# A change to a kernel

A Trainium2 kernel in raw Bass. Each change is traced through the code before it is run; then its result is given, and at the end why.

## The inputs

From the reference program:

~~~python
kernel_name = 'mk_adj_resnorm_d2_adj_r2_95c6bc'
_drawn_inputs = setup_inputs
def setup_inputs(seed: int=0):
    np.random.seed(seed)
    _w = jnp.asarray
    def _rec_inputs():
        import jax
        import jax.numpy as jnp
        _gk = jax.random.key(seed)
        x = -0.0002928 + 1 * jax.random.normal(jax.random.fold_in(_gk, 1), (2048, 512), jnp.float32)
        _a = jax.random.bernoulli(jax.random.fold_in(_gk, 2), 0.00390625, (2048, 2048))
        _a = jnp.logical_or(_a, jnp.swapaxes(_a, -1, -2))
        _a = jnp.logical_or(_a, jnp.eye(2048, dtype=bool))
        _af = _a.astype(jnp.float32)
        adj = _af
        return (x, adj)
    x, adj = _rec_inputs()
    def _L0_gnn_setup():
        import jax, jax.numpy as jnp
        import numpy as np
        N = 2048
        D_IN = 512
        H = 16
        DH = D_IN // H
        ALPHA = 0.2
        MASK_VAL = -65500.0
        key = jax.random.key(seed)
        ks = jax.random.split(key, 7)
        x = jax.random.normal(ks[0], (N, D_IN), dtype=jnp.float32)
        adj = jax.random.randint(ks[1], (N, N), 0, 2).astype(jnp.float32)
        s = 1.0 / np.sqrt(D_IN)
        W_seq = jax.random.normal(ks[2], (D_IN, D_IN), dtype=jnp.float32) * s
        a1 = jax.random.normal(ks[3], (DH,), dtype=jnp.float32) / np.sqrt(DH)
        a2 = jax.random.normal(ks[4], (DH,), dtype=jnp.float32) / np.sqrt(DH)
        W_out = jax.random.normal(ks[5], (D_IN, D_IN), dtype=jnp.float32) * s
        b_out = jax.random.normal(ks[6], (D_IN,), dtype=jnp.float32) * 0.01
        return {'x': x, 'adj': adj, 'W_seq': W_seq, 'a1': a1, 'a2': a2, 'W_out': W_out, 'b_out': b_out}
    _L0_gnn_all = _L0_gnn_setup()
    _L0_gnn_in = {k: v for k, v in _L0_gnn_all.items() if k in ('W_seq', 'a1', 'a2', 'W_out', 'b_out')}
    del _L0_gnn_all
    def _L1_gnn_setup():
        import jax, jax.numpy as jnp
        import numpy as np
        N = 4096
        D = 512
        def adjacent_mat(adj):
            adj = adj + jnp.eye(adj.shape[0], dtype=adj.dtype)
            deg = jnp.sum(adj, axis=1)
            dinv = jnp.where(deg > 0, deg ** (-0.5), 0.0).astype(adj.dtype)
            return dinv[:, None] * adj * dinv[None, :]
        key = jax.random.key(seed)
        k1, k2 = jax.random.split(key)
        x = jax.random.normal(k1, (N, D), dtype=jnp.float32)
        Coefficient2 = 1e-08 * jnp.ones((N, N), dtype=jnp.float32)
        A = jax.random.uniform(k2, (N, N), dtype=jnp.float32)
        return {'x': x, 'Coefficient2': Coefficient2, 'A': A}
    _L1_gnn_all = _L1_gnn_setup()
    _L1_gnn_in = {k: v for k, v in _L1_gnn_all.items() if k in ()}
    del _L1_gnn_all
    return {'x': x, 'adj': adj, 'L0_gnn_W_seq': _L0_gnn_in['W_seq'], 'L0_gnn_a1': _L0_gnn_in['a1'], 'L0_gnn_a2': _L0_gnn_in['a2'], 'L0_gnn_W_out': _L0_gnn_in['W_out'], 'L0_gnn_b_out': _L0_gnn_in['b_out']}
def setup_inputs(seed=0):
    import zlib
    import numpy as np
    out = dict(_drawn_inputs(seed))
    spreads = {}
    factors = {}
    for name, (base, spread) in spreads.items():
        noise = np.random.default_rng([zlib.crc32(name.encode()), seed]).standard_normal(out[name].shape)
        drawn = base * np.exp(spread * noise) if base else spread * noise
        out[name] = jnp.asarray(drawn.astype(out[name].dtype))
    for name, factor in factors.items():
        out[name] = (out[name] * factor).astype(out[name].dtype)
    return out
~~~

## The kernel

This version passes the check below. Parts that the changes do not touch are left out, as marked.

~~~python
from contextlib import ExitStack
import concourse.bass as bass
from concourse import mybir
F32 = mybir.dt.float32
F16 = mybir.dt.float16
BF16 = mybir.dt.bfloat16
ALU = mybir.AluOpType
ACT = mybir.ActivationFunctionType
AX = mybir.AxisListType
RMAX = bass.bass_isa.ReduceOp.max
P = 128
N, D, H = 2048, 512, 16
DH = D // H
T = N // P
KC = D // P
ALPHA = 0.2
EPS = 1e-5
STEP = float(2 ** 30)
TOP = float(2 ** 14)
VC = DH + 1
PAIR = 2 * VC
SPLIT = 2 * PAIR
WH = D // 2 + H
GROUP = 2
NG = T // GROUP
SLOTS = 4
T_SCALE = 2.0 ** 8
W_SCALE = 2.0 ** 5
HALF = T // 2
AR = 4
VECTOR_STEPS = (1, 3, 5)
VALUES_AT, LOW_AT, FINISH_AT = 1, 5, (3, 4, 6, 7)
TAKE_AT, HIGH_AT = 2, 4
def bank_of(i):
    return (i // 3, i % 3 * SPLIT) if i < 12 else (4 + (i - 12) // 2, (i - 12) % 2 * SPLIT)
def first_in_bank(i):
    return bank_of(i)[1] == 0
def gat_gcn_kernel(nc, x_d, adj_d, wseq_d, a1_d, a2_d, wout_d, bout_d, out_d):
    ctx = ExitStack()
    with ctx:
        def sb(name, shape, dt):
            return ctx.enter_context(nc.sbuf_tensor(name, shape, dt))
        def sem(name):
            return ctx.enter_context(nc.semaphore(name))
        s1_d = nc.dram_tensor("s1_rows", [H, N], F32, kind="Internal").ap()
        adjT = sb("adjT", [P, T, N], F16)
        hid = sb("hid", [P, T * D], F32)
        seq = sb("seq", [P, T * D], F32)
# ... lines 49 to 53 left out
        rho = sb("rho", [P, H, T], F32)
        big_s2 = sb("big_s2", [P, H, T], F32)
        rowsum = sb("rowsum", [P, T], F32)
        colsum = sb("colsum", [P, T], F32)
        dinv = sb("dinv", [P, 3, T], F32)
        stat = sb("stat", [P, 2, H], F32)
        gstat = sb("gstat", [P, 2, H], F32)
        mv = sb("mv", [P, T, 2], F32)
        mv_one = sb("mv_one", [P, 2, 2], F32)
        bst = sb("bst", [P, 2, 6], F32)
        tiny = sb("tiny", [P, 2, T], F32)
        std = sb("std", [P, 2], F32)
        rden = sb("rden", [P, T], F32)
        seq_t = seq[:, :].rearrange("p (t n) -> p t n", t=T)
        seq_h = seq[:, :].rearrange("p (t h d) -> p t h d", t=T, h=H)
# ... lines 69 to 75 left out
        q_row = hid[:, 5248:5504].rearrange("p (h t) -> p h t", h=H)
        q_hi = hid[:, 5504:5760].rearrange("p (h t) -> p h t", h=H)
        avec = hid[:, 5760:5824].rearrange("p (e d) -> p e d", e=2)
        wtmp = [hid[:, 5824:7872], area1[:, 6144:8192]]
        a_in = area1[:, 0:4096].rearrange("p (u n) -> p u n", u=2)
        a16 = area1[:, 4096:6144].bitcast(F16).rearrange("p (u n) -> p u n", u=2)
        s1row = area2[0:H, 8320:8320 + N]
# ... lines 83 to 88 left out
        wout = seq[:, 0:2048].rearrange("p (c n) -> p c n", c=KC)
        x_res = seq[:, 2048:3072].rearrange("p (u n) -> p u n", u=2)
        bout = seq[:, 3072:3584]
        junk = seq[:, 3584:4608].bitcast(F16)
        h_in = area2[:, 6144:7168].rearrange("p (u n) -> p u n", u=2)
        hT = area2[:, 7168:8192].rearrange("p (u c n) -> p u c n", u=2, c=KC)
        pre = area2[:, 8192:9216].rearrange("p (u n) -> p u n", u=2)
        expm = area2[:, 9216:10240].rearrange("p (u n) -> p u n", u=2)
        rows = area1[:, :].rearrange("p (t n) -> p t n", t=T)
        t_split = hid[:, :].bitcast(F16).rearrange("p (s t n) -> p s t n", s=2, t=T)
        w_split = seq[:, :].bitcast(F16).rearrange("p (s t n) -> p s t n", s=2, t=T)
        a_half = area2[:, 0:4096].rearrange("p (u n) -> p u n", u=AR)
        s_ring = area2[:, 4096:6144].bitcast(F16).rearrange("p (u n) -> p u n", u=AR)
        psum = ctx.enter_context(nc.psum_tensor("psum", [P, 8, 512], F32))
        psum16 = psum[:, :, :].bitcast(F16)
        names = """ident_ready a12_loaded wseq_loaded w_a2 wa_ready x_transposed xT_ready
            a_cast a_transposed adj_evac_v adj_evac_s seq_mm seq_evac s2_stats stats_reduced tables_in
            tables_exp s1_transposed s1_copied s1_stored col_done
            val_ready high_ready low_ready rhs_ready step_s mask_ready pe_group sums_ready bout_loaded wout_loaded
            hid_ready h_copied h_transposed hT_ready proj_done pre_ready exp_done row_ready var_ready std_ready
            t_high t_ready x_norm s_ready w_high w_ready y_ready y_used out_done stored v_chain""".split()
        S = {n: sem(n) for n in names}
        x_loaded = [sem(f"x_loaded{u}") for u in range(2)]
        a_loaded = [sem(f"a_loaded{u}") for u in range(2)]
# ... lines 113 to 118 left out
        def w_head(e):
            return w_all[:, :, e, 0:D // 2].rearrange("p c (h d) -> p c h d", d=DH)
        def a_head(a):
            return avec[:, a:a + 1, :].unsqueeze(1).to_broadcast([P, KC, H // 2, DH])
        def fold_view(a, e):
            return wtmp[a].rearrange("p (e c h d) -> p e c h d", e=2, c=KC, d=DH)[:, e]
        block = ctx.enter_context(nc.Block())
        def u_count(h, u):
            return 8 * h + (16 - 8 * u)
        def pass_loops(g):
            return ((HALF * g, True), (HALF * (1 - g), False))
        @block.sync
        def _(sp):
            for c in range(KC):
                sp.dma_start(w_all[:, c, :, 0:D // 2], wseq_d[c * P:(c + 1) * P, :].rearrange("p (e n) -> p e n", e=2)
                             ).then_inc(S["wseq_loaded"], 16)
            for a, d in enumerate((a1_d, a2_d)):
                sp.dma_start(avec[:, a, :], d.rearrange("(o n) -> o n", o=1).to_broadcast([P, DH])
                             ).then_inc(S["a12_loaded"], 16)
            def load(t, u, again):
                if again is not None:
                    sp.wait_ge(S["x_transposed"], again)
                sp.dma_start(x_in[:, u, :], x_t[:, t, :]).then_inc(x_loaded[u], 16)
                if again is not None:
                    sp.wait_ge(S["a_cast"], again)
                sp.dma_start(a_in[:, u, :], adj_t[:, t, :]).then_inc(a_loaded[u], 16)
            for u in range(2):
                load(u, u, None)
            with sp.Fori(1, T // 2) as p:
                for u in range(2):
                    load(2 * p + u, u, 2 * p + u - 1)
            sp.wait_ge(S["s1_copied"], 1)
            sp.dma_start(s1_d, s1row).then_inc(S["s1_stored"], 16)
            sp.wait_ge(S["s1_stored"], 16)
            def spread(h, u):
                sp.dma_start(s1b[:, u, :], s1_d[bass.ds(h, 1), :].to_broadcast([P, N])).then_inc(s1b_loaded[u], 16)
            spread(0, 0)
            spread(1, 1)
            with sp.Fori(1, H // 2) as p:
                for u in range(2):
                    sp.wait_ge(S["mask_ready"], NG * (2 * p + u - 1))
                    spread(2 * p + u, u)
            sp.wait_ge(S["rhs_ready"], H)
            sp.dma_start(wout, wout_d.rearrange("(c p) n -> p c n", p=P)).then_inc(S["wout_loaded"], 16)
            sp.dma_start(bout, bout_d.rearrange("(o n) -> o n", o=1).to_broadcast([P, D])
                         ).then_inc(S["bout_loaded"], 16)
            for u in range(2):
                sp.dma_start(x_res[:, u, :], x_t[:, u, :]).then_inc(xr_loaded[u], 16)
            sp.wait_ge(S["mask_ready"], NG * H)
            for u in range(AR):
                sp.dma_start(a_half[:, u, :], adj_t[:, u, 0:1024]).then_inc(ah_loaded[u], 16)
            with sp.Fori(1, T // 2) as p:
                for u in range(2):
                    sp.wait_ge(S["row_ready"], 2 * p + u - 1)
                    sp.dma_start(x_res[:, u, :], x_t[:, 2 * p + u, :]).then_inc(xr_loaded[u], 16)
            done = AR
            for g in range(2):
                for first, _ in pass_loops(g):
                    skip = 1 if done == AR and g == 0 and first == 0 else 0
                    with sp.Fori(skip, HALF // AR) as p:
                        for u in range(AR):
                            sp.wait_ge(S["s_ready"], AR * p + u + 1 + (done - AR) - AR * skip)
                            sp.dma_start(a_half[:, u, :],
                                         adj_t[:, AR * p + (first + u), 1024 * g:1024 * g + 1024]
                                         ).then_inc(ah_loaded[u], 16)
                    done += HALF - AR * skip
            with sp.Fori(0, T) as t:
                sp.wait_ge(S["out_done"], t + 1)
                sp.dma_start(out_t[:, t, :], rows[:, t, :]).then_inc(S["stored"], 16)
            sp.wait_ge(S["stored"], 16 * T)
        @block.gpsimd
        def _(pool):
            pool.memset(ident[:, :], 0.0).then_inc(S["ident_ready"], 1)
            pool.wait_ge(S["ident_ready"], 1)
            pool.affine_select(out=ident[:, :], in_=ident[:, :], compare_op=ALU.not_equal, fill=1.0,
                               base=0, pattern=[[-1, P]], channel_multiplier=1).then_inc(S["ident_ready"], 1)
            pool.wait_ge(S["ident_ready"], 2)
            pool.tensor_copy(ident16[:, :], ident[:, :]).then_inc(S["ident_ready"], 1)
            pool.wait_ge(S["wseq_loaded"], 16 * KC)
            pool.wait_ge(S["a12_loaded"], 32)
            for e in range(2):
                ins = pool.tensor_tensor(fold_view(1, e), w_head(e), a_head(1), ALU.mult)
            ins.then_inc(S["w_a2"], 1)
            pool.wait_ge(S["s2_stats"], 1)
            pool.partition_all_reduce(gstat[:, :, :].rearrange("p a h -> p (a h)"),
                                      stat[:, :, :].rearrange("p a h -> p (a h)"), P, RMAX
                                      ).then_inc(S["stats_reduced"], 1)
        @block.scalar
        def _(act):
            def cast(t, u, reused, count):
                act.wait_ge(a_loaded[u], 16 * count)
                if reused is not None:
                    act.wait_ge(S["a_transposed"], reused)
                act.activation(a16[:, u, :], a_in[:, u, :], ACT.Copy,
                               accum_out=rowsum[:, bass.ds(t, 1)]).then_inc(S["a_cast"], 1)
            def evacuate(t, u):
                act.wait_ge(S["x_transposed"], t + 1)
# ... lines 216 to 237 left out
            def high(h, u):
                act.wait_ge(S["val_ready"], h + 1)
                if type(h) is not int or h >= 2:
                    act.wait_ge(S["pe_group"], NG * (h - 1))
                act.activation(rhs[:, u, :, 0:3:2, 0:VC], val, ACT.Copy).then_inc(S["high_ready"], 1)
# ... lines 243 to 279 left out
            take_sums(H - 1)
            def copy_h(t, u):
                if type(t) is not int or t >= 2:
                    act.wait_ge(S["h_transposed"], t - 1)
                act.activation(h_in[:, u, :], hid[:, bass.ts(t, D)], ACT.Copy).then_inc(S["h_copied"], 1)
            def copy_hT(t, u):
                act.wait_ge(S["h_transposed"], t + 1)
                if type(t) is not int or t >= 2:
                    act.wait_ge(S["proj_done"], t - 1)
                act.activation(hT[:, u, :, :].rearrange("p c n -> p (c n)"), psum[:, 6 + u, :], ACT.Copy
                               ).then_inc(S["hT_ready"], 1)
            def exp_t(t, u):
                act.wait_ge(S["pre_ready"], t + 1)
                act.activation(expm[:, u, :], expm[:, u, :], ACT.Exp).then_inc(S["exp_done"], 1)
            def column_sum(t):
                if type(t) is not int or t > 0:
                    act.wait_ge(S["col_done"], t)
                act.activation(junk, adjT[:, t, :], ACT.Copy, accum_out=colsum[:, bass.ds(t, 1)]
                               ).then_inc(S["col_done"], 1)
            act.wait_ge(S["rhs_ready"], H)
            column_sum(0)
            act.wait_ge(S["hid_ready"], H)
            copy_h(0, 0)
            copy_h(1, 1)
            copy_hT(0, 0)
            with act.Fori(0, T // 2 - 1) as p:
                copy_hT(2 * p + 1, 1)
                copy_h(2 * p + 2, 0)
                exp_t(2 * p, 0)
                column_sum(2 * p + 1)
                copy_hT(2 * p + 2, 0)
                copy_h(2 * p + 3, 1)
                exp_t(2 * p + 1, 1)
                column_sum(2 * p + 2)
            copy_hT(T - 1, 1)
            exp_t(T - 2, 0)
            column_sum(T - 1)
            exp_t(T - 1, 1)
            act.wait_ge(S["var_ready"], 1)
            act.activation(tiny[:, :, :], tiny[:, :, :], ACT.Sqrt).then_inc(S["std_ready"], 1)
            with act.Fori(0, T) as t:
                act.wait_ge(S["x_norm"], t + 1)
                act.activation(t_split[:, 0, t, :], rows[:, t, :], ACT.Copy,
                               scale=dinv[:, 1, bass.ds(t, 1)]).then_inc(S["t_high"], 1)
            for g in range(2):
                act.wait_ge(S["pe_group"], NG * H + T * (g + 1))
                for b in range(HALF):
                    i = HALF * g + b
                    act.activation(w_split[:, 0, i, :], psum[:, b, :], ACT.Copy,
                                   scale=dinv[:, 2, i:i + 1]).then_inc(S["w_high"], 1)
            with act.Fori(0, T // 2) as p:
                for u in range(2):
                    act.wait_ge(S["var_ready"], 2 * p + u + 2)
                    act.activation(std[:, u:u + 1], std[:, u:u + 1], ACT.Sqrt).then_inc(S["std_ready"], 1)
        @block.vector
        def _(dve):
            links = [0]
            def link(ins, base=0):
                links[0] += 1
                ins.then_inc(S["v_chain"], 1)
                dve.wait_ge(S["v_chain"], base + links[0])
            dve.wait_ge(S["wseq_loaded"], 16 * KC)
            dve.wait_ge(S["a12_loaded"], 32)
# ... lines 343 to 402 left out
            def masks(h, u, g, fresh=False):
                q = NG * h + g
                k = 2
                if g in VECTOR_STEPS:
                    k = 1
                    j = GROUP * g + 1
                    if not fresh:
                        dve.wait_ge(S["pe_group"], q - SLOTS + 1)
                    dve.wait_ge(s1b_loaded[u], u_count(h, u))
                    dve.scalar_tensor_tensor(ring[:, g % SLOTS, 1, :], s1b[:, u, :], big_s2[:, h, j:j + 1],
                                             adjT[:, j, :], ALU.is_lt, ALU.mult)
                j = GROUP * g
                dve.wait_ge(S["step_s"], q + 1)
                dve.tensor_tensor(ring[:, g % SLOTS, 0:k, :], ring_bf[:, g % SLOTS, 0:k, :], adjT[:, j:j + k, :],
                                  ALU.min).then_inc(S["mask_ready"], 1)
            V = S["v_chain"]
            def finish(h, part, base):
# ... lines 420 to 432 left out
                else:
# ... lines 434 to 436 left out
                    dve.tensor_tensor(hid_h[:, :, h, :], sums[:, :, 0, 0:DH],
                                      rden[:, :].unsqueeze(2).to_broadcast([P, T, DH]), ALU.mult
                                      ).then_inc(S["hid_ready"], 1)
            def between(h, u, g, last=False):
                if g == VALUES_AT and not last:
                    values(h + 1)
                if g == LOW_AT and not last:
                    low(h + 1, 1 - u)
                if g in FINISH_AT and not (type(h) is int and h == 0):
                    finish(h - 1, FINISH_AT.index(g), n0 + 4 * (h - 1))
            dve.wait_ge(S["tables_exp"], 3)
            values(0)
            low(0, 0)
            for g in range(NG):
                masks(0, 0, g, fresh=g < SLOTS)
                between(0, 0, g)
            with dve.Fori(0, H // 2 - 1) as p:
                for h, u in ((2 * p + 1, 1), (2 * p + 2, 0)):
                    for g in range(NG):
                        masks(h, u, g)
# ... lines 457 to 462 left out
            base = n0 + 4 * H
            def elu_in(t, u, base):
                dve.wait_ge(S["proj_done"], t + 1)
                dve.tensor_tensor(pre[:, u, :], psum[:, u, :], bout, ALU.add).then_inc(V, 1)
                dve.wait_ge(V, base + 1)
                dve.tensor_scalar(expm[:, u, :], pre[:, u, :], 0.0, None, ALU.min).then_inc(S["pre_ready"], 1)
            def elu_out(t, u, count, base):
                dve.wait_ge(S["exp_done"], t + 1)
                dve.scalar_tensor_tensor(pre[:, u, :], pre[:, u, :], 0.0, expm[:, u, :], ALU.max, ALU.add
                                         ).then_inc(V, 1)
                dve.wait_ge(V, base + 1)
                dve.wait_ge(xr_loaded[u], count)
                dve.scalar_tensor_tensor(pre[:, u, :], pre[:, u, :], -1.0, x_res[:, u, :], ALU.add, ALU.add
                                         ).then_inc(S["row_ready"], 1)
                dve.wait_ge(S["row_ready"], t + 1)
                dve.bn_stats(bst[:, u, :], pre[:, u, :]).then_inc(V, 1)
                dve.wait_ge(V, base + 2)
                dve.tensor_scalar(rows[:, t, :], pre[:, u, :], 1.0, None, ALU.mult)
                dve.bn_aggr(mv_one[:, u, :], bst[:, u, :]).then_inc(V, 1)
                dve.wait_ge(V, base + 3)
                dve.tensor_scalar(mv[:, t, :], mv_one[:, u, :], 1.0, None, ALU.mult).then_inc(V, 1)
            dve.wait_ge(S["bout_loaded"], 16)
            dve.wait_ge(S["hid_ready"], H)
            elu_in(0, 0, base)
            with dve.Fori(0, T // 2 - 1) as p:
                for u in range(2):
                    elu_in(2 * p + (u + 1), 1 - u, base + 1 + 5 * (2 * p + u))
                    elu_out(2 * p + u, u, 16 * p + 16, base + 2 + 5 * (2 * p + u))
            elu_in(T - 1, 1, base + 1 + 5 * (T - 2))
            elu_out(T - 2, 0, 8 * T, base + 2 + 5 * (T - 2))
            elu_out(T - 1, 1, 8 * T, base + 1 + 5 * (T - 1))
            links[0] = base + 5 * T
            dve.wait_ge(V, links[0])
            dve.wait_ge(S["col_done"], T)
            dve.tensor_scalar(tiny[:, 0, :], mv[:, :, 1], EPS, None, ALU.add)
            link(dve.tensor_tensor(dinv[:, 0, :], rowsum[:, :], colsum[:, :], ALU.add))
            link(dve.tensor_scalar(dinv[:, 0, :], dinv[:, 0, :], 0.5, 1.0, ALU.mult, ALU.add))
            dve.tensor_scalar(dinv[:, 1, :], dinv[:, 0, :], 0.0, None, ALU.is_gt)
            dve.tensor_scalar(tiny[:, 1, :], dinv[:, 0, :], 1e-30, None, ALU.max).then_inc(S["var_ready"], 1)
            dve.wait_ge(S["std_ready"], 1)
            link(dve.reciprocal(tiny[:, :, :], tiny[:, :, :]))
            dve.tensor_copy(mv[:, :, 1], tiny[:, 0, :])
            link(dve.tensor_tensor(dinv[:, 0, :], tiny[:, 1, :], dinv[:, 1, :], ALU.mult))
            dve.tensor_scalar(dinv[:, 1, :], dinv[:, 0, :], T_SCALE, None, ALU.mult)
            link(dve.tensor_scalar(dinv[:, 2, :], dinv[:, 0, :], 0.5 * W_SCALE / T_SCALE, None, ALU.mult))
            def norm(t):
                dve.tensor_scalar(rows[:, t, :], rows[:, t, :], mv[:, t, 0:1], mv[:, t, 1:2],
                                  ALU.subtract, ALU.mult).then_inc(S["x_norm"], 1)
            def t_low(t):
                dve.wait_ge(S["x_norm"], t + 1)
                dve.wait_ge(S["t_high"], t + 1)
                dve.scalar_tensor_tensor(t_split[:, 1, t, :], rows[:, t, :], dinv[:, 1, bass.ds(t, 1)],
                                         t_split[:, 0, t, :], ALU.mult, ALU.subtract).then_inc(S["t_ready"], 1)
            def s_tile(g, jt, n, u, diagonal, count):
                dve.wait_ge(ah_loaded[u], count)
                if type(n) is not int or n >= AR:
                    dve.wait_ge(S["pe_group"], NG * H + n - AR + 1)
                ins = dve.tensor_tensor(s_ring[:, u, :], a_half[:, u, :],
                                        adjT[:, jt, 1024 * g:1024 * g + 1024], ALU.add)
                if diagonal:
                    ins.then_inc(V, 1)
                    dve.wait_ge(V, links[0] + 1 + (n if g == 0 else n - T + HALF))
                    spot = s_ring[:, u, bass.ds((jt - HALF * g) * P, P)]
                    ins = dve.scalar_tensor_tensor(spot, ident[:, :], 2.0, spot, ALU.mult, ALU.add)
                ins.then_inc(S["s_ready"], 1)
            dve.wait_ge(S["h_transposed"], T)
            dve.wait_ge(S["proj_done"], T)
            n = 0
            for g in range(2):
                for first, diagonal in pass_loops(g):
                    with dve.Fori(0, HALF // AR) as p:
                        for u in range(AR):
                            t = AR * p + (first + u)
                            if g == 0:
                                norm(t)
                            s_tile(g, t, AR * p + (n + u), u, diagonal, 16 * p + (16 * (n // AR) + 16))
                            if g == 0:
                                t_low(t)
                    n += HALF
                dve.wait_ge(S["pe_group"], NG * H + T * (g + 1))
                for b in range(HALF):
                    i = HALF * g + b
                    dve.wait_ge(S["w_high"], i + 1)
                    dve.scalar_tensor_tensor(w_split[:, 1, i, :], psum[:, b, :], dinv[:, 2, i:i + 1],
                                             w_split[:, 0, i, :], ALU.mult, ALU.subtract
                                             ).then_inc(S["w_ready"], 1)
            links[0] += T
            base = links[0]
            def last_norm(t, u, base):
                dve.wait_ge(S["y_ready"], t + 1)
                dve.scalar_tensor_tensor(pre[:, u, :], psum[:, u, :], 1.0 / W_SCALE, rows[:, t, :],
                                         ALU.mult, ALU.add).then_inc(S["y_used"], 1)
                dve.wait_ge(S["y_used"], t + 1)
                dve.bn_stats(bst[:, u, :], pre[:, u, :]).then_inc(V, 1)
                dve.wait_ge(V, base + 1)
                dve.memset(std[:, u:u + 1], EPS)
                dve.bn_aggr(mv_one[:, u, :], bst[:, u, :]).then_inc(V, 1)
                dve.wait_ge(V, base + 2)
                dve.tensor_tensor(std[:, u:u + 1], mv_one[:, u, 1:2], std[:, u:u + 1], ALU.add
                                  ).then_inc(S["var_ready"], 1)
                dve.wait_ge(S["std_ready"], t + 2)
                dve.reciprocal(std[:, u:u + 1], std[:, u:u + 1]).then_inc(V, 1)
                dve.wait_ge(V, base + 3)
                dve.tensor_scalar(rows[:, t, :], pre[:, u, :], mv_one[:, u, 0:1], std[:, u:u + 1],
                                  ALU.subtract, ALU.mult).then_inc(S["out_done"], 1)
            with dve.Fori(0, T // 2) as p:
                for u in range(2):
                    last_norm(2 * p + u, u, base + 3 * (2 * p + u))
        @block.tensor
        def _(pe):
            pe.wait_ge(S["ident_ready"], 3)
            def turn_adj(t, u, reused):
                pe.wait_ge(S["a_cast"], t + 1)
                for half in range(2):
                    if reused:
                        pe.wait_ge(S["adj_evac_s" if half else "adj_evac_v"], t)
                    for b in range(8):
                        ins = pe.transpose(psum16[:, 4 + half, b * P:(b + 1) * P],
                                           a16[:, u, (8 * half + b) * P:(8 * half + b + 1) * P], ident16[:, :])
                    ins.then_inc(S["a_transposed"], 1)
            def project(t, u, count, reused):
                pe.wait_ge(x_loaded[u], count)
                for c in range(KC):
# ... lines 586 to 628 left out
            def head(h, u, reused):
                pe.wait_ge(S["rhs_ready"], h + 1)
                for g in range(NG):
                    head_group(h, u, g, reused)
# ... lines 633 to 638 left out
            def turn_h(t, u, reused):
                pe.wait_ge(S["h_copied"], t + 1)
                if reused is not None:
                    pe.wait_ge(S["hT_ready"], reused)
                for c in range(KC):
                    ins = pe.transpose(psum[:, 6 + u, c * P:(c + 1) * P], h_in[:, u, c * P:(c + 1) * P], ident[:, :])
                ins.then_inc(S["h_transposed"], 1)
            def project_h(t, u, reused):
                pe.wait_ge(S["hT_ready"], t + 1)
                if reused is not None:
                    pe.wait_ge(S["pre_ready"], reused)
                for c in range(KC):
                    ins = pe.matmul(psum[:, u, :], hT[:, u, c, :], wout[:, c, :], start=c == 0, stop=c == KC - 1)
                ins.then_inc(S["proj_done"], 1)
# ... lines 653 to 664 left out
            turn_h(T - 1, 1, T - 2)
            project_h(T - 2, 0, T - 3)
            project_h(T - 1, 1, T - 2)
            def s_step(jt, n, u, first):
                pe.wait_ge(S["t_ready"], jt + 1)
                pe.wait_ge(S["s_ready"], n + 1)
                for b in range(HALF):
                    for s in range(2):
                        ins = pe.matmul(psum[:, b, :], s_ring[:, u, b * P:(b + 1) * P], t_split[:, s, jt, :],
                                        start=first and s == 0, stop=True, skip_group_check=True)
                ins.then_inc(S["pe_group"], 1)
            pe.wait_ge(S["pre_ready"], T)
            n = 0
            for g in range(2):
                if g:
                    pe.wait_ge(S["w_ready"], HALF)
                for first, diagonal in pass_loops(g):
                    skip = 1 if diagonal else 0
                    if skip:
                        for u in range(AR):
                            s_step(first + u, n + u, u, u == 0)
                    with pe.Fori(skip, HALF // AR) as p:
                        for u in range(AR):
                            s_step(AR * p + (first + u), AR * p + (n + u), u, False)
                    n += HALF
            def y_tile(i, u, reused):
                if reused is not None:
                    pe.wait_ge(S["y_used"], reused)
                for j in range(T):
                    if type(i) is int and i == 0:
                        pe.wait_ge(S["w_ready"], j + 1)
                    for s in range(2):
                        ins = pe.matmul(psum[:, u, :], adjT[:, j, bass.ts(i, P)], w_split[:, s, j, :],
                                        start=j == 0 and s == 0, stop=j == T - 1 and s == 1)
                ins.then_inc(S["y_ready"], 1)
            pe.wait_ge(S["w_ready"], HALF + 2)
            y_tile(0, 0, None)
            y_tile(1, 1, None)
# ... lines 703 to 705 left out
_INS = ["x", "adj", "L0_gnn_W_seq", "L0_gnn_a1", "L0_gnn_a2", "L0_gnn_W_out", "L0_gnn_b_out"]
def kernel(**inputs):
# ... lines 708 to 713 left out
    for name in _INS:
        a = _np.ascontiguousarray(inputs[name])
        arrays[f"in_{name}_dram"] = a
        args.append(nc.dram_tensor(f"in_{name}_dram", a.shape, _mybir.dt.from_np(a.dtype), kind="ExternalInput").ap())
    args.append(nc.dram_tensor("out_0_dram", (N, D), F32, kind="ExternalOutput").ap())
# ... lines 719 to 722 left out
~~~

## The check

Each version is built for the chip and then run in the instruction-level simulator with its race detector on. The run must end, and the outputs must be finite and agree with the reference within bounds. A version can fail by a data race, a semaphore race, a deadlock, NaN or inf, wrong values, a read of memory that it has not written, or a refusal by the build. The simulator fills memory that was never written with NaN and refuses most reads of bytes that still belong to an earlier tile.

## Change 1, to the kernel above

~~~diff
--- before.py
+++ after.py
@@ -30,7 +30,7 @@
 AR = 4
 VECTOR_STEPS = (1, 3, 5)
 VALUES_AT, LOW_AT, FINISH_AT = 1, 5, (3, 4, 6, 7)
-TAKE_AT, HIGH_AT = 2, 4
+TAKE_AT, HIGH_AT = 1, 4
 def bank_of(i):
     return (i // 3, i % 3 * SPLIT) if i < 12 else (4 + (i - 12) // 2, (i - 12) % 2 * SPLIT)
 def first_in_bank(i):
@@ -54,15 +54,15 @@
         rho = sb("rho", [P, H, T], F32)
         big_s2 = sb("big_s2", [P, H, T], F32)
         rowsum = sb("rowsum", [P, T], F32)
-        colsum = sb("colsum", [P, T], F32)
+        degree = sb("degree", [P, T], F32)
         dinv = sb("dinv", [P, 3, T], F32)
         stat = sb("stat", [P, 2, H], F32)
         gstat = sb("gstat", [P, 2, H], F32)
-        mv = sb("mv", [P, T, 2], F32)
-        mv_one = sb("mv_one", [P, 2, 2], F32)
+        mv = sb("mv", [P, 2, 2], F32)
+        rstd = sb("rstd", [P, 2], F32)
+        power = sb("power", [P, T], F32)
+        eps = sb("eps", [P, 1], F32)
         bst = sb("bst", [P, 2, 6], F32)
-        tiny = sb("tiny", [P, 2, T], F32)
-        std = sb("std", [P, 2], F32)
         rden = sb("rden", [P, T], F32)
         seq_t = seq[:, :].rearrange("p (t n) -> p t n", t=T)
         seq_h = seq[:, :].rearrange("p (t h d) -> p t h d", t=T, h=H)
@@ -76,6 +76,7 @@
         q_row = hid[:, 5248:5504].rearrange("p (h t) -> p h t", h=H)
         q_hi = hid[:, 5504:5760].rearrange("p (h t) -> p h t", h=H)
         avec = hid[:, 5760:5824].rearrange("p (e d) -> p e d", e=2)
+        col_acc = hid[:, 5824:6848].bitcast(F16).rearrange("p (j n) -> p j n", j=T)
         wtmp = [hid[:, 5824:7872], area1[:, 6144:8192]]
         a_in = area1[:, 0:4096].rearrange("p (u n) -> p u n", u=2)
         a16 = area1[:, 4096:6144].bitcast(F16).rearrange("p (u n) -> p u n", u=2)
@@ -89,7 +90,6 @@
         wout = seq[:, 0:2048].rearrange("p (c n) -> p c n", c=KC)
         x_res = seq[:, 2048:3072].rearrange("p (u n) -> p u n", u=2)
         bout = seq[:, 3072:3584]
-        junk = seq[:, 3584:4608].bitcast(F16)
         h_in = area2[:, 6144:7168].rearrange("p (u n) -> p u n", u=2)
         hT = area2[:, 7168:8192].rearrange("p (u c n) -> p u c n", u=2, c=KC)
         pre = area2[:, 8192:9216].rearrange("p (u n) -> p u n", u=2)
@@ -103,10 +103,11 @@
         psum16 = psum[:, :, :].bitcast(F16)
         names = """ident_ready a12_loaded wseq_loaded w_a2 wa_ready x_transposed xT_ready
             a_cast a_transposed adj_evac_v adj_evac_s seq_mm seq_evac s2_stats stats_reduced tables_in
-            tables_exp s1_transposed s1_copied s1_stored col_done
+            tables_exp s1_transposed s1_copied s1_stored dinv_ready
             val_ready high_ready low_ready rhs_ready step_s mask_ready pe_group sums_ready bout_loaded wout_loaded
-            hid_ready h_copied h_transposed hT_ready proj_done pre_ready exp_done row_ready var_ready std_ready
-            t_high t_ready x_norm s_ready w_high w_ready y_ready y_used out_done stored v_chain""".split()
+            hid_ready h_copied h_transposed hT_ready proj_done pre_ready exp_done row_ready var_ready rstd_ready
+            t_high t_ready x_norm s_ready bank_done w_high w_ready y_ready y_used out_done stored
+            v_chain p_chain""".split()
         S = {n: sem(n) for n in names}
         x_loaded = [sem(f"x_loaded{u}") for u in range(2)]
         a_loaded = [sem(f"a_loaded{u}") for u in range(2)]
@@ -199,10 +200,50 @@
             for e in range(2):
                 ins = pool.tensor_tensor(fold_view(1, e), w_head(e), a_head(1), ALU.mult)
             ins.then_inc(S["w_a2"], 1)
+            pool.memset(eps[:, :], EPS)
+            pool.memset(power[:, :], -0.5).then_inc(S["p_chain"], 1)
+            pool.wait_ge(S["wa_ready"], 1)
+            pool.memset(col_acc, 0.0).then_inc(S["p_chain"], 1)
+            with pool.Fori(0, T) as t:
+                pool.wait_ge(S["adj_evac_v"], t + 1)
+                pool.wait_ge(S["adj_evac_s"], t + 1)
+                pool.wait_ge(S["p_chain"], t + 2)
+                pool.tensor_tensor(col_acc, col_acc, adjT[:, :, bass.ts(t, P)], ALU.add
+                                   ).then_inc(S["p_chain"], 1)
             pool.wait_ge(S["s2_stats"], 1)
             pool.partition_all_reduce(gstat[:, :, :].rearrange("p a h -> p (a h)"),
                                       stat[:, :, :].rearrange("p a h -> p (a h)"), P, RMAX
                                       ).then_inc(S["stats_reduced"], 1)
+            links = [2 + T]
+            def link(ins):
+                links[0] += 1
+                ins.then_inc(S["p_chain"], 1)
+                pool.wait_ge(S["p_chain"], links[0])
+            pool.wait_ge(S["p_chain"], links[0])
+            pool.wait_ge(S["a_cast"], T)
+            width = P // 2
+            while width:
+                link(pool.tensor_tensor(col_acc[:, :, 0:width], col_acc[:, :, 0:width],
+                                        col_acc[:, :, width:2 * width], ALU.add))
+                width //= 2
+            link(pool.tensor_copy(degree[:, :], col_acc[:, :, 0]))
+            link(pool.tensor_tensor(degree[:, :], degree[:, :], rowsum[:, :], ALU.add))
+            link(pool.tensor_scalar(degree[:, :], degree[:, :], 0.5, 1.0, ALU.mult, ALU.add))
+            link(pool.tensor_scalar(dinv[:, 1, :], degree[:, :], 0.0, None, ALU.is_gt))
+            link(pool.tensor_scalar(degree[:, :], degree[:, :], 1e-30, None, ALU.max))
+            link(pool.tensor_tensor(dinv[:, 0, :], degree[:, :], power[:, :], ALU.pow))
+            link(pool.tensor_tensor(dinv[:, 0, :], dinv[:, 0, :], dinv[:, 1, :], ALU.mult))
+            link(pool.tensor_scalar(dinv[:, 1, :], dinv[:, 0, :], T_SCALE, None, ALU.mult))
+            pool.tensor_scalar(dinv[:, 2, :], dinv[:, 0, :], 0.5 * W_SCALE / T_SCALE, None, ALU.mult
+                               ).then_inc(S["dinv_ready"], 1)
+            with pool.Fori(0, T) as p:
+                for u in range(2):
+                    pool.wait_ge(S["var_ready"], 2 * p + u + 1)
+                    pool.tensor_tensor(mv[:, u, 1:2], mv[:, u, 1:2], eps[:, :], ALU.add
+                                       ).then_inc(S["p_chain"], 1)
+                    pool.wait_ge(S["p_chain"], 2 * p + (u + links[0] + 1))
+                    pool.tensor_tensor(rstd[:, u:u + 1], mv[:, u, 1:2], power[:, 0:1], ALU.pow
+                                       ).then_inc(S["rstd_ready"], 1)
         @block.scalar
         def _(act):
             def cast(t, u, reused, count):
@@ -291,46 +332,41 @@
             def exp_t(t, u):
                 act.wait_ge(S["pre_ready"], t + 1)
                 act.activation(expm[:, u, :], expm[:, u, :], ACT.Exp).then_inc(S["exp_done"], 1)
-            def column_sum(t):
-                if type(t) is not int or t > 0:
-                    act.wait_ge(S["col_done"], t)
-                act.activation(junk, adjT[:, t, :], ACT.Copy, accum_out=colsum[:, bass.ds(t, 1)]
-                               ).then_inc(S["col_done"], 1)
-            act.wait_ge(S["rhs_ready"], H)
-            column_sum(0)
+            def t_high(t):
+                act.wait_ge(S["x_norm"], t + 1)
+                act.activation(t_split[:, 0, t, :], rows[:, t, :], ACT.Copy,
+                               scale=dinv[:, 1, bass.ds(t, 1)]).then_inc(S["t_high"], 1)
+            act.wait_ge(S["dinv_ready"], 1)
             act.wait_ge(S["hid_ready"], H)
             copy_h(0, 0)
             copy_h(1, 1)
             copy_hT(0, 0)
-            with act.Fori(0, T // 2 - 1) as p:
-                copy_hT(2 * p + 1, 1)
-                copy_h(2 * p + 2, 0)
-                exp_t(2 * p, 0)
-                column_sum(2 * p + 1)
+            copy_hT(1, 1)
+            copy_h(2, 0)
+            exp_t(0, 0)
+            with act.Fori(0, T // 2 - 2) as p:
                 copy_hT(2 * p + 2, 0)
                 copy_h(2 * p + 3, 1)
                 exp_t(2 * p + 1, 1)
-                column_sum(2 * p + 2)
+                t_high(2 * p)
+                copy_hT(2 * p + 3, 1)
+                copy_h(2 * p + 4, 0)
+                exp_t(2 * p + 2, 0)
+                t_high(2 * p + 1)
+            copy_hT(T - 2, 0)
+            copy_h(T - 1, 1)
+            exp_t(T - 3, 1)
+            t_high(T - 4)
             copy_hT(T - 1, 1)
             exp_t(T - 2, 0)
-            column_sum(T - 1)
+            t_high(T - 3)
             exp_t(T - 1, 1)
-            act.wait_ge(S["var_ready"], 1)
-            act.activation(tiny[:, :, :], tiny[:, :, :], ACT.Sqrt).then_inc(S["std_ready"], 1)
-            with act.Fori(0, T) as t:
-                act.wait_ge(S["x_norm"], t + 1)
-                act.activation(t_split[:, 0, t, :], rows[:, t, :], ACT.Copy,
-                               scale=dinv[:, 1, bass.ds(t, 1)]).then_inc(S["t_high"], 1)
-            for g in range(2):
-                act.wait_ge(S["pe_group"], NG * H + T * (g + 1))
-                for b in range(HALF):
-                    i = HALF * g + b
-                    act.activation(w_split[:, 0, i, :], psum[:, b, :], ACT.Copy,
-                                   scale=dinv[:, 2, i:i + 1]).then_inc(S["w_high"], 1)
-            with act.Fori(0, T // 2) as p:
-                for u in range(2):
-                    act.wait_ge(S["var_ready"], 2 * p + u + 2)
-                    act.activation(std[:, u:u + 1], std[:, u:u + 1], ACT.Sqrt).then_inc(S["std_ready"], 1)
+            t_high(T - 2)
+            t_high(T - 1)
+            for i in range(T):
+                act.wait_ge(S["bank_done"], i + 1)
+                act.activation(w_split[:, 0, i, :], psum[:, i % HALF, :], ACT.Copy,
+                               scale=dinv[:, 2, i:i + 1]).then_inc(S["w_high"], 1)
         @block.vector
         def _(dve):
             links = [0]
@@ -450,6 +486,7 @@
             for g in range(NG):
                 masks(0, 0, g, fresh=g < SLOTS)
                 between(0, 0, g)
+            dve.wait_ge(S["dinv_ready"], 1)
             with dve.Fori(0, H // 2 - 1) as p:
                 for h, u in ((2 * p + 1, 1), (2 * p + 2, 0)):
                     for g in range(NG):
@@ -466,57 +503,53 @@
                 dve.tensor_tensor(pre[:, u, :], psum[:, u, :], bout, ALU.add).then_inc(V, 1)
                 dve.wait_ge(V, base + 1)
                 dve.tensor_scalar(expm[:, u, :], pre[:, u, :], 0.0, None, ALU.min).then_inc(S["pre_ready"], 1)
-            def elu_out(t, u, count, base):
+            def elu_out(t, u, count, base, first=False):
                 dve.wait_ge(S["exp_done"], t + 1)
                 dve.scalar_tensor_tensor(pre[:, u, :], pre[:, u, :], 0.0, expm[:, u, :], ALU.max, ALU.add
                                          ).then_inc(V, 1)
                 dve.wait_ge(V, base + 1)
                 dve.wait_ge(xr_loaded[u], count)
-                dve.scalar_tensor_tensor(pre[:, u, :], pre[:, u, :], -1.0, x_res[:, u, :], ALU.add, ALU.add
+                dve.scalar_tensor_tensor(rows[:, t, :], pre[:, u, :], -1.0, x_res[:, u, :], ALU.add, ALU.add
                                          ).then_inc(S["row_ready"], 1)
                 dve.wait_ge(S["row_ready"], t + 1)
-                dve.bn_stats(bst[:, u, :], pre[:, u, :]).then_inc(V, 1)
+                if not first:
+                    norm(t - 1, 1 - u)
+                dve.bn_stats(bst[:, u, :], rows[:, t, :]).then_inc(V, 1)
                 dve.wait_ge(V, base + 2)
-                dve.tensor_scalar(rows[:, t, :], pre[:, u, :], 1.0, None, ALU.mult)
-                dve.bn_aggr(mv_one[:, u, :], bst[:, u, :]).then_inc(V, 1)
-                dve.wait_ge(V, base + 3)
-                dve.tensor_scalar(mv[:, t, :], mv_one[:, u, :], 1.0, None, ALU.mult).then_inc(V, 1)
-            dve.wait_ge(S["bout_loaded"], 16)
-            dve.wait_ge(S["hid_ready"], H)
-            elu_in(0, 0, base)
-            with dve.Fori(0, T // 2 - 1) as p:
-                for u in range(2):
-                    elu_in(2 * p + (u + 1), 1 - u, base + 1 + 5 * (2 * p + u))
-                    elu_out(2 * p + u, u, 16 * p + 16, base + 2 + 5 * (2 * p + u))
-            elu_in(T - 1, 1, base + 1 + 5 * (T - 2))
-            elu_out(T - 2, 0, 8 * T, base + 2 + 5 * (T - 2))
-            elu_out(T - 1, 1, 8 * T, base + 1 + 5 * (T - 1))
-            links[0] = base + 5 * T
-            dve.wait_ge(V, links[0])
-            dve.wait_ge(S["col_done"], T)
-            dve.tensor_scalar(tiny[:, 0, :], mv[:, :, 1], EPS, None, ALU.add)
-            link(dve.tensor_tensor(dinv[:, 0, :], rowsum[:, :], colsum[:, :], ALU.add))
-            link(dve.tensor_scalar(dinv[:, 0, :], dinv[:, 0, :], 0.5, 1.0, ALU.mult, ALU.add))
-            dve.tensor_scalar(dinv[:, 1, :], dinv[:, 0, :], 0.0, None, ALU.is_gt)
-            dve.tensor_scalar(tiny[:, 1, :], dinv[:, 0, :], 1e-30, None, ALU.max).then_inc(S["var_ready"], 1)
-            dve.wait_ge(S["std_ready"], 1)
-            link(dve.reciprocal(tiny[:, :, :], tiny[:, :, :]))
-            dve.tensor_copy(mv[:, :, 1], tiny[:, 0, :])
-            link(dve.tensor_tensor(dinv[:, 0, :], tiny[:, 1, :], dinv[:, 1, :], ALU.mult))
-            dve.tensor_scalar(dinv[:, 1, :], dinv[:, 0, :], T_SCALE, None, ALU.mult)
-            link(dve.tensor_scalar(dinv[:, 2, :], dinv[:, 0, :], 0.5 * W_SCALE / T_SCALE, None, ALU.mult))
-            def norm(t):
-                dve.tensor_scalar(rows[:, t, :], rows[:, t, :], mv[:, t, 0:1], mv[:, t, 1:2],
+                if not first:
+                    t_low(t - 1)
+                dve.bn_aggr(mv[:, u, :], bst[:, u, :]).then_inc(S["var_ready"], 1)
+            def norm(t, u):
+                dve.wait_ge(S["rstd_ready"], t + 1)
+                dve.tensor_scalar(rows[:, t, :], rows[:, t, :], mv[:, u, 0:1], rstd[:, u:u + 1],
                                   ALU.subtract, ALU.mult).then_inc(S["x_norm"], 1)
             def t_low(t):
                 dve.wait_ge(S["x_norm"], t + 1)
                 dve.wait_ge(S["t_high"], t + 1)
                 dve.scalar_tensor_tensor(t_split[:, 1, t, :], rows[:, t, :], dinv[:, 1, bass.ds(t, 1)],
                                          t_split[:, 0, t, :], ALU.mult, ALU.subtract).then_inc(S["t_ready"], 1)
+            dve.wait_ge(S["bout_loaded"], 16)
+            dve.wait_ge(S["dinv_ready"], 1)
+            dve.wait_ge(S["hid_ready"], H)
+            elu_in(0, 0, base)
+            elu_in(1, 1, base + 1)
+            elu_out(0, 0, 16, base + 2, first=True)
+            with dve.Fori(0, T // 2 - 1) as p:
+                elu_in(2 * p + 2, 0, base + 4 + 6 * p)
+                elu_out(2 * p + 1, 1, 16 * p + 16, base + 5 + 6 * p)
+                elu_in(2 * p + 3, 1, base + 7 + 6 * p)
+                elu_out(2 * p + 2, 0, 16 * p + 32, base + 8 + 6 * p)
+            elu_out(T - 1, 1, 8 * T, base + 4 + 6 * (T // 2 - 1))
+            norm(T - 1, 1)
+            t_low(T - 1)
+            links[0] = base + 3 * T
+            dve.wait_ge(V, links[0])
             def s_tile(g, jt, n, u, diagonal, count):
                 dve.wait_ge(ah_loaded[u], count)
                 if type(n) is not int or n >= AR:
-                    dve.wait_ge(S["pe_group"], NG * H + n - AR + 1)
+                    dve.wait_ge(S["pe_group"], n + (NG * H - AR + 1 - g))
+                    if g and type(n) is not int:
+                        dve.wait_ge(S["bank_done"], HALF)
                 ins = dve.tensor_tensor(s_ring[:, u, :], a_half[:, u, :],
                                         adjT[:, jt, 1024 * g:1024 * g + 1024], ALU.add)
                 if diagonal:
@@ -533,13 +566,8 @@
                     with dve.Fori(0, HALF // AR) as p:
                         for u in range(AR):
                             t = AR * p + (first + u)
-                            if g == 0:
-                                norm(t)
                             s_tile(g, t, AR * p + (n + u), u, diagonal, 16 * p + (16 * (n // AR) + 16))
-                            if g == 0:
-                                t_low(t)
                     n += HALF
-                dve.wait_ge(S["pe_group"], NG * H + T * (g + 1))
                 for b in range(HALF):
                     i = HALF * g + b
                     dve.wait_ge(S["w_high"], i + 1)
@@ -548,26 +576,26 @@
                                              ).then_inc(S["w_ready"], 1)
             links[0] += T
             base = links[0]
-            def last_norm(t, u, base):
+            def last_norm(t, u):
+                dve.wait_ge(S["rstd_ready"], t + (T + 1))
+                dve.tensor_scalar(rows[:, t, :], pre[:, u, :], mv[:, u, 0:1], rstd[:, u:u + 1],
+                                  ALU.subtract, ALU.mult).then_inc(S["out_done"], 1)
+            def last_rows(t, u, first=False):
                 dve.wait_ge(S["y_ready"], t + 1)
                 dve.scalar_tensor_tensor(pre[:, u, :], psum[:, u, :], 1.0 / W_SCALE, rows[:, t, :],
                                          ALU.mult, ALU.add).then_inc(S["y_used"], 1)
                 dve.wait_ge(S["y_used"], t + 1)
                 dve.bn_stats(bst[:, u, :], pre[:, u, :]).then_inc(V, 1)
-                dve.wait_ge(V, base + 1)
-                dve.memset(std[:, u:u + 1], EPS)
-                dve.bn_aggr(mv_one[:, u, :], bst[:, u, :]).then_inc(V, 1)
-                dve.wait_ge(V, base + 2)
-                dve.tensor_tensor(std[:, u:u + 1], mv_one[:, u, 1:2], std[:, u:u + 1], ALU.add
-                                  ).then_inc(S["var_ready"], 1)
-                dve.wait_ge(S["std_ready"], t + 2)
-                dve.reciprocal(std[:, u:u + 1], std[:, u:u + 1]).then_inc(V, 1)
-                dve.wait_ge(V, base + 3)
-                dve.tensor_scalar(rows[:, t, :], pre[:, u, :], mv_one[:, u, 0:1], std[:, u:u + 1],
-                                  ALU.subtract, ALU.mult).then_inc(S["out_done"], 1)
-            with dve.Fori(0, T // 2) as p:
-                for u in range(2):
-                    last_norm(2 * p + u, u, base + 3 * (2 * p + u))
+                dve.wait_ge(V, base + 1 + t)
+                if not first:
+                    last_norm(t - 1, 1 - u)
+                dve.bn_aggr(mv[:, u, :], bst[:, u, :]).then_inc(S["var_ready"], 1)
+            last_rows(0, 0, first=True)
+            with dve.Fori(0, T // 2 - 1) as p:
+                last_rows(2 * p + 1, 1)
+                last_rows(2 * p + 2, 0)
+            last_rows(T - 1, 1)
+            last_norm(T - 1, 1)
         @block.tensor
         def _(pe):
             pe.wait_ge(S["ident_ready"], 3)
@@ -665,28 +693,35 @@
             turn_h(T - 1, 1, T - 2)
             project_h(T - 2, 0, T - 3)
             project_h(T - 1, 1, T - 2)
-            def s_step(jt, n, u, first):
+            def s_step(jt, n, u, first, last=False, g=0):
                 pe.wait_ge(S["t_ready"], jt + 1)
                 pe.wait_ge(S["s_ready"], n + 1)
                 for b in range(HALF):
+                    if first and g:
+                        pe.wait_ge(S["w_ready"], b + 1)
                     for s in range(2):
                         ins = pe.matmul(psum[:, b, :], s_ring[:, u, b * P:(b + 1) * P], t_split[:, s, jt, :],
                                         start=first and s == 0, stop=True, skip_group_check=True)
-                ins.then_inc(S["pe_group"], 1)
+                    if last:
+                        ins.then_inc(S["bank_done"], 1)
+                if not last:
+                    ins.then_inc(S["pe_group"], 1)
             pe.wait_ge(S["pre_ready"], T)
             n = 0
             for g in range(2):
-                if g:
-                    pe.wait_ge(S["w_ready"], HALF)
-                for first, diagonal in pass_loops(g):
-                    skip = 1 if diagonal else 0
-                    if skip:
-                        for u in range(AR):
-                            s_step(first + u, n + u, u, u == 0)
-                    with pe.Fori(skip, HALF // AR) as p:
-                        for u in range(AR):
-                            s_step(AR * p + (first + u), AR * p + (n + u), u, False)
-                    n += HALF
+                (first, _), (second, _) = pass_loops(g)
+                for u in range(AR):
+                    s_step(first + u, n + u, u, u == 0, g=g)
+                with pe.Fori(1, HALF // AR) as p:
+                    for u in range(AR):
+                        s_step(AR * p + (first + u), AR * p + (n + u), u, False)
+                n += HALF
+                with pe.Fori(0, HALF // AR - 1) as p:
+                    for u in range(AR):
+                        s_step(AR * p + (second + u), AR * p + (n + u), u, False)
+                n += HALF
+                for u in range(AR):
+                    s_step(second + HALF - AR + u, n - AR + u, u, False, last=u == AR - 1)
             def y_tile(i, u, reused):
                 if reused is not None:
                     pe.wait_ge(S["y_used"], reused)
~~~

### Trace

1. The diff in order.
   - `TAKE_AT` 2 to 1: the ACT slot in the head loop.
   - SBUF tensors: `colsum`, `tiny`, `std`, `mv_one` go; `degree`, `rstd`, `power`, `eps` come; `mv` shrinks to [P,2,2].
   - `col_acc` is a new view on `hid[:, 5824:6848]`; `junk` goes.
   - Semaphores: `dinv_ready`, `rstd_ready`, `bank_done`, `p_chain` come; `col_done`, `std_ready` go.
   - Pool: column sums of `adjT`, `dinv`, then 32 reciprocal roots by `ALU.pow`.
   - ACT: `column_sum` goes; `t_high` moves into the projection pipeline; `w_high` is paced by `bank_done`.
   - DVE: a `dinv_ready` wait before head 1; `norm` and `t_low` move into `elu_out`; `last_norm` is split.
   - PE: the last step of each g increments `bank_done` per bank instead of `pe_group`.

2. `col_acc`. 1024 fp32 words are 2048 fp16, that is 16 x 128. It overlaps `wtmp[0]`, and `pool.wait_ge(S["wa_ready"], 1)` precedes the memset; the increment of `wa_ready` is in a left-out line. Tile t waits for `adj_evac_v` and `adj_evac_s` at t+1 and `p_chain` at t+2: t=0 needs 2 (two memsets), t=7 needs 9, t=15 needs 17. The loop leaves 18, equal to `links = [2 + T]`. Counts up to 2048 are exact in fp16. Seven folds (width 64 to 1) and eight more links give 33. The first writer of `hid` results is `finish(0)`, in head 1, behind `dve.wait_ge(S["dinv_ready"], 1)`. This place closes, as far as printed.

3. Pool operands. All are SBUF, so the PSUM ban does not apply. Whether fp32 `ALU.pow` is accepted in `tensor_tensor` on this engine the Trainium skill does not say; it stays a small open risk.

4. `mv` and `rstd` handshake. `bn_aggr` of tile t raises `var_ready` to t+1; Pool adds eps, waits for `p_chain` 34+t, writes `rstd[u]` and raises `rstd_ready` to t+1. Could Pool overwrite `rstd[0]` for tile 2 while `norm(0)` reads it? `norm(0)` is in `elu_out(1)`, and tile 2's `bn_aggr` is in `elu_out(2)`, later on the DVE queue, which the skill calls strict FIFO. Closed. There are 16 first and 16 last increments, and `Fori(0, T)` times two is 32.

5. `v_chain` counts. `elu_in` adds 1 and `elu_out` adds 2. After `elu_out(0)` the count is base+4. p=0 runs base+4, +5, +7, +8 and ends at +10; p=6 starts at +40 and ends at +46; `elu_out(15)` ends at +48 = 3*T. The `x_res` counts for tiles 1, 2 and 14 are 16, 32 and 128, which match the loads.

6. Does moving `t_high` deadlock ACT? `t_high(0)` follows `exp_t(1)` and needs `norm(0)`, in `elu_out(1)`, after `elu_in(2)`, which needs `proj_done` 3. ACT has issued `copy_hT(2)` and `copy_h(3)` before that, so PE can supply tile 2 (part of the PE loop is left out). At the end, `t_high(13)` needs `elu_in(15)`, fed by `copy_hT(15)` ahead of it. No cycle appears.

7. Which bytes does the moved `t_low` write? `t_split = hid[:, :].bitcast(F16).rearrange("p (s t n) -> p s t n", s=2, t=T)`. In fp32 words of `hid`, `t_split[:, 0, t]` is [256t, 256t+256) and `t_split[:, 1, t]` is [4096+256t, 4096+256t+256). The input of `copy_h(k)` is `hid[:, bass.ts(t, D)]`, words [512k, 512k+512). So `t_high(t)` lands on tile t//2, already read by an earlier ACT copy. But `t_low(t)` lands on tile 8 + t//2.

8. Is tile 8 copied before `t_low(0)`? The former order had `dve.wait_ge(S["h_transposed"], T)` ahead of the `t_low` loop, which meant that all `copy_h` had finished. That wait still stands, but now after the `elu_out` loop. `t_low(0)` runs in `elu_out(1)` behind `x_norm` 1 and `t_high` 1 only. ACT then has issued `copy_h` up to about tile 3 or 4. `copy_h(8)` is in p=2, after `t_high(4)`, which needs `norm(4)`, after `t_low(3)` on DVE. So words 4096 to 4607 are overwritten by `t_low(0)` and `t_low(1)` before `copy_h(8)` reads them, on every schedule. The heads' result for that tile is lost.

9. Is every such pair ordered, or do some race? `copy_h(8+j)` is preceded on ACT by `t_high(j+4)`, which implies `norm(j+4)` and so DVE work through `t_low(j+3)`. The writers of that tile are `t_low(2j)` and `t_low(2j+1)`. For j = 0, 1, 2 the later one, 1, 3 or 5, is within j+3 = 3, 4 or 5: ordered, with wrong data. For j=3, `copy_h(11)` reads words 5632 to 6143. It follows `t_high(7)`, which guarantees only through `t_low(6)`. `t_low(7)` writes words 5888 to 6143 and waits for `x_norm` 8 and `t_high` 8.

10. Could another wait order that pair? After `t_high(7)` ACT issues `copy_hT(10)` (`h_transposed` 11, `proj_done` 9) and `copy_h(11)` (`h_transposed` 10). None of these depends on `t_low(7)`: printed `project_h` waits for `hT_ready` and `pre_ready`, and `t_low` raises only `t_ready`, used later by `s_step`. In the other direction `t_low(7)` needs only `t_high(7)`, issued before `copy_h(11)`. So a DVE write and an ACT read of the same SBUF words are unordered. The same holds for `t_low(8)` on words 6144 to 6399 against `copy_h(12)`, which follows `t_high(8)`.

11. Would the overwritten bytes give NaN first? Two small fp16 residuals read as one fp32 have a modest top half, so a small finite number is the likely result. It reaches the output as wrong values, compared only after the run.

12. Remaining places. `s_tile` at n=16, g=1 waits for `pe_group` 128+12, too low by itself for step 12, but `bank_done` 8 means that step 15 has finished on a queue whose matmuls complete in program order. At n=20, 128+16 counts steps 0 to 14 and 16. `s_step` for g=1 waits for `w_ready` b+1 per bank before overwriting it. `last_rows` waits for `base + 1 + t`, one `v_chain` increment each. These close.

13. Forecast. The fault is that `t_low` writes the upper half of `hid` while `copy_h` has yet to read it. Tiles 8 to 10 are certainly corrupted, which alone would show as wrong values at the final comparison. The unordered pair `t_low(7)` with `copy_h(11)` is met during the run by the race detector, before outputs are compared. A data race is expected first.

Verdict before the run: it fails with a data race (chance of passing: 3 in 100).

### Result

The version failed with a data race.

~~~text
RaceCondition: Single-core race (core 0)
WRITE(hid) without proper synchronization with prior op READ(hid) which is Activation instruction #348, but this WRITE is only synchronized with Activation instructions through #346.
Prior Instruction I-908 : ACT Activation out=[dt.float32@area2_set+6656:[[10432, 128], [1, 512]]] in=[dt.float32@hid_set:R[Activation_tmp_906][[8192, 128], [1, 512]], 0, 1, 0] func=ActivationFunctionType.Copy  update:S[h_copied]++1
Current Instruction I-1616 : DVE TensorScalarPtr out=[dt.float16@hid_set:R[DVE_tmp_1614][[16384, 128], [1, 512]]] in=[dt.float32@area1_set:R[DVE_tmp_1542][[8192, 128], [1, 512]], dt.float32@dinv_set:R[DVE_tmp_1621][[48, 128], [1, 1]], dt.float16@hid_set:R[DVE_tmp_1625][[16384, 128], [1, 512]]] op0=AluOpType.mult reverse0=False op1=AluOpType.subtract reverse1=False apply_transpose=False is_tensor_scalar_addr=False is_scalar_tensor_tensor=True is_tensor_tensor_scan=False negate_second_output=False  update:S[t_ready]++1
~~~

## Trying a fix

Steps 7 to 10 found this: activation #348 is `copy_h(11)` reading `hid`, and I-1616 is `t_low(7)`, ordered only through #346, `t_high(7)`. A repair can put both halves of tile t on words `copy_h(t)` has read, which also cures step 8's corruption without delaying `t_low`.

~~~diff
--- before.py
+++ after.py
@@ -96,5 +96,5 @@
         expm = area2[:, 9216:10240].rearrange("p (u n) -> p u n", u=2)
         rows = area1[:, :].rearrange("p (t n) -> p t n", t=T)
-        t_split = hid[:, :].bitcast(F16).rearrange("p (s t n) -> p s t n", s=2, t=T)
+        t_split = hid[:, :].bitcast(F16).rearrange("p (t s n) -> p s t n", s=2, t=T)
         w_split = seq[:, :].bitcast(F16).rearrange("p (s t n) -> p s t n", s=2, t=T)
         a_half = area2[:, 0:4096].rearrange("p (u n) -> p u n", u=AR)
~~~

With t outermost, the halves of tile t fill words 512t to 512t+511 of `hid`, exactly what `copy_h(t)` reads. `copy_hT(t)` already waits for that copy's transpose before `t_high(t)`, and `t_low(t)` waits for `t_high(t)`. Each half stays 512 contiguous fp16, and no count or space changes. The remaining risk is a later fault in the `bank_done` hand-over or the last normalisation, not reached before; their printed counts close. Chance of passing: 88 in 100.

The patched version failed with a data race.

~~~text
RaceCondition: Single-core race (core 0)
WRITE(area2) without proper synchronization with prior op READ(area2) which is DVE instruction #616, but this WRITE is only synchronized with DVE instructions through #615.
Prior Instruction I-2113 : DVE TensorScalarPtr out=[dt.float32@area1_set:R[DVE_tmp_2111][[8192, 128], [1, 512]]] in=[dt.float32@area2_set+8192:[[10432, 128], [1, 512]], dt.float32@mv_set:[[4, 128], [1, 1]], dt.float32@rstd_set:[[2, 128], [1, 1]]] op0=AluOpType.subtract reverse0=False op1=AluOpType.mult reverse1=False apply_transpose=False is_tensor_scalar_addr=False is_scalar_tensor_tensor=False is_tensor_tensor_scan=False negate_second_output=False  update:S[out_done]++1
[cut]
~~~

### A second try, on top of the first

The `hid` race is gone; a fault hidden behind it now shows. I-2113, DVE #616, is `last_norm` of an even tile: it reads `pre[:, 0, :]` at area2+8192 and raises `out_done`. The report of the write is cut, but on printed lines only `last_rows` two tiles on writes there in this phase. For the first pair, `last_rows(1)` waits for `v_chain` after `bn_stats`, #615, then issues `last_norm(0)` and `bn_aggr`. `last_rows(2)` waits for `y_ready` only and overwrites `pre[:, 0, :]`. The former code waited later through `y_used` and `v_chain` of the next tile; the split of `last_norm` removed that. A repair here can wait for `out_done` at t before the next tile's write. After `bn_aggr` of tile t the count is positive, and both halves are covered.

~~~diff
--- before.py
+++ after.py
@@ -591,4 +591,6 @@
                     last_norm(t - 1, 1 - u)
                 dve.bn_aggr(mv[:, u, :], bst[:, u, :]).then_inc(S["var_ready"], 1)
+                if not first:
+                    dve.wait_ge(S["out_done"], t)
             last_rows(0, 0, first=True)
             with dve.Fori(0, T // 2 - 1) as p:
~~~

Inside `last_rows(t)`, `last_norm(t - 1)` has raised `out_done` to t, so the wait is always met and orders that read before the next write of the same half of `pre`. It covers `mv` as well. `bst` is ordered through `var_ready` and `rstd_ready`, and later increments of `out_done` follow the wait. No cycle is added. What remains is the numerical comparison, including `ALU.pow` on Pool, not yet reached. Chance of passing: 87 in 100.

The patched version passed the check.

The runs confirm both halves: after the layout patch the check stopped at another buffer, and with the `out_done` wait it passed (not run on a chip). The layout cures the `hid` fault and keeps `t_low` early. The wait supplies the order that the check asks for, no more; it gives up only the freedom of DVE to run on before `last_norm(t - 1)` completes. The first forecast's "their printed counts close" covered counts, not reuse of `pre`. No further place shows.

## Why change 1 failed

The deciding rule, from the code and the message, is that a write must be ordered against another engine's earlier read of the same bytes. Before the change, `dve.wait_ge(S["h_transposed"], T)` stood ahead of every `t_low` and covered all `copy_h`.

A chip would be harmed by this too: the semaphores order `t_low(0)` and `t_low(1)` before `copy_h(8)`, so the heads' result in tile 8 is lost.

The second fault's rule comes from its message and the printed lines, since the writing instruction is cut from the report and is inferred to be `last_rows`: the check wants an earlier read covered by a wait before the buffer is rewritten, even when both instructions are on DVE. The engine's queue is strict FIFO, as the Trainium skill's page "TensorE: Matmul & The Clock Gate" states. Nothing printed shows that a chip would lose data in this second pair.

The trace in hindsight. Step 9 decided it, and it holds, with steps 7 and 10. Step 12's "These close" tested only counts in `last_rows`; it did not ask whether `last_norm(t - 2)` is known to have finished reading `pre[:, u, :]` before that buffer is rewritten, and the second run failed there. Steps 2 and 6 leaned on left-out lines, and step 3 left `ALU.pow` open. The pass of the patched version settles these for the check, since both patches leave those lines alone. Step 11's modest finite values are a guess.

To carry over. When a loop's writes move earlier, past a wait that covered all readers of an aliased buffer, compute the word range of each trip's write against the reader's tiles, including the second half of a split view. When a helper is split, ask again which wait covers the last read of each buffer before its next write; matching counts do not answer that.
